# A change to a kernel

A Trainium2 kernel in Tile for eight cores. Each change is traced through the code before it is run; then its result is given, and at the end why.

## The inputs

From the reference program:

~~~python
kernel_name = 'mk_adaln_d1_jaxref_r8_3d26af'
~~~

The reference program's inputs, by name, type and shape, before any split over the cores:

~~~text
L0_attn_x: bfloat16 [32, 256, 128]
L0_attn_wq: bfloat16 [128, 8, 128]
L0_attn_wk: bfloat16 [128, 8, 128]
L0_attn_wv: bfloat16 [128, 8, 128]
L0_attn_wo: bfloat16 [8, 128, 128]
L0_ffn_Wr: bfloat16 [128, 8]
L0_ffn_br: bfloat16 [8]
L0_ffn_W1: bfloat16 [8, 128, 512]
L0_ffn_b1: bfloat16 [8, 512]
L0_ffn_W2: bfloat16 [8, 512, 128]
L0_ffn_b2: bfloat16 [8, 128]
L0_c: bfloat16 [32, 128]
L0_wmod: bfloat16 [128, 768]
~~~

## The kernel

This version passes the check below.

~~~python
import numpy as np
import ml_dtypes
import concourse.bass as bass
from concourse import mybir
BF = mybir.dt.bfloat16
F32 = mybir.dt.float32
ACT = mybir.ActivationFunctionType
ALU = mybir.AluOpType
AX = mybir.AxisListType
NB = 4
H = 8
EPS_LN = 1e-5
SAFE_HI, SAFE_LO = 1e25, 1e-25
EPS_QK = 128 * 1e-6
class Op:
    def __init__(self, eng, us, need=(), make=None, take=(), give=(), loose=False, small=0.0):
        self.eng, self.us, self.need, self.make, self.take, self.give, self.loose, self.small = eng, us, need, make, take, give, loose, small
class Planner:
    HOP = 0.22
    EASE = 0.02
    MULG = [0, 1, 0, 0, 0, 1, 0, 0]
    SQA = [0, 0, 0, 0, 0, 0, 1, 1]
    SQQ = [0, 0, 0, 0, 1, 1, 0, 1]
    MULG2 = [1, 0, 0, 1, 1, 1, 1, 1]
    CCG = [0, 0, 0, 1, 0, 0, 0, 0]
    OWA = [0, 1, 1, 0, 0, 0, 0, 0, 1, 0, 1, 1, 1, 0, 1, 1]
    HA = [1, 0, 0, 0]
    H2A = [0, 1, 1, 1]
    LATE = [0, 0, 1, 1]
    TICK, PHASE = 3.4133, 1.84
    PRIO = [-16, -7.8, 7.0, 35.6, -14.6, -14.5, -6.6, -2.7, 0.5, -5.4, -25.5, 8.4, -1.2, 3.7, 6.2, -19.5, -7.4, -4.6, -2.5, 12.4, 30.3, -6.5, -9.4, 15.5, -22.6, 4.8, -2.3, 6.2, -9.5, 2.4, 13.3, 2.4, 43.5, -0.6, 6.3, 2.5, 27.6, -16.5, -23.6, 6.8, 6.7, 13.2, -15.5, 1.6, 6.4, 45.5, -102.6, 27.3, 8.5, 12.6, 18.5, -46.6, 3.8, 4.7, 6.2, 11.5, 15.4, 66.3, -8.6, 8.5, 19.4, -56.7, -15.5, 11.6, 22.5, 36.4, 0.8, 8.7, 10.2, 14.5, -1.4, 6.4, 11.5, 1.4, -5.7, 5.5, 24.6, 5.5, 41.4, -22.2, 8.7, -7.8, 31.5, 2.4, 44.3, 5.4, 39.5, 21.4, 55.3, -16.5, 18.6, 2.5, 25.4, 0.8, 24.7, 35.2, 1.5, -8.6, -1.5, 10.4, -30.7, -23.5, 36.6, -10.5, 142.4, 4.8, 3.7, 47.2, 5.5, 0.4, 14.3, -53.1, 3.5, -4.8, 11.5, 11.2]
    CAP = {"bk": 5, "zz": 3, "raw": 5, "sq": 4, "cs": 2, "rot": 6, "rb": 4, "pt": 4, "ow": 2, "hid": 3}
    def __init__(self):
        self.free = {"P": 4.0, "A": 3.0, "V": 5.0, "G": 1.0}
        self.done = {"x0": (4.5, "X"), "x1": (6.5, "X"), "wv": (8.0, "X")}
        self.cols = {}
        self.back = {t: [(0.0, None)] * n for t, n in self.CAP.items()}
    def start(self, op):
        t = self.free[op.eng]
        for k in op.need:
            if k not in self.done:
                return None
            end, eng = self.done[k]
            t = max(t, end + (self.HOP if eng != op.eng else 0.0))
        for tag in set(op.take):
            n = op.take.count(tag)
            if len(self.back[tag]) < n:
                return None
            t = max(t, sorted(self.back[tag])[n - 1][0] + self.HOP)
        return t
    def pe(self, t, op):
        t += op.small
        left = (op.us - op.small) * 1950
        warm = lambda i: self.cols.get(i, 0) >= 3300
        while left > 1e-6:
            i = int((t + self.PHASE) // self.TICK)
            rate = 1200 if not warm(i - 1) else 1950 if warm(i - 2) else 2400
            n = min(left, max(1.0, ((i + 1) * self.TICK - self.PHASE - t) * rate))
            self.cols[i] = self.cols.get(i, 0) + n
            left -= n
            t += n / rate
        return t
    def run(self, threads):
        live = []
        for rank, g in threads:
            op = next(g, None)
            if op is not None:
                live.append([rank, g, op, None])
        while live:
            best = None
            for th in live:
                op = th[2]
                t = self.start(op)
                if t is not None and th[3] is not None and th[3][1] != op.eng:
                    t = max(t, th[3][0] + self.HOP)
                elif t is not None and th[3] is not None:
                    t = max(t, th[3][0])
                if t is not None and (best is None or t + self.EASE * th[0] < best[0]):
                    best = (t + self.EASE * th[0], t, th)
            assert best is not None, [(th[0], th[2].eng, th[2].need, th[2].take) for th in live]
            _, t, th = best
            op = th[2]
            end = self.pe(t, op) if op.eng == "P" else t + op.us
            self.free[op.eng] = end
            for tag in op.take:
                self.back[tag].sort()
                self.back[tag].pop(0)
            for tag in op.give:
                self.back[tag].append((end, None))
            try:
                th[2] = next(th[1])
                th[3] = (end, op.eng) if not th[2].loose else None
            except StopIteration:
                live.remove(th)
            if op.make is not None:
                self.done[op.make] = (end, op.eng)
def input_shard_spec():
    ax = ("core_a", "core_b", "hbm")
    return {"L0_attn_x": (ax, None, None), "L0_c": (ax, None)}
def _consts():
    pos = np.arange(256, dtype=np.float64)[None, :]
    freq = 1250.0 ** (-np.arange(64, dtype=np.float64) / 64)[:, None]
    rad = pos * freq
    cos = np.tile(np.cos(rad), (2, 1))
    sin = np.tile(np.sin(rad), (2, 1))
    ident = np.eye(128)
    i = np.arange(128)
    neg = np.where(i[None, :] < i[:, None], -1e30, 0.0)
    half = np.zeros((128, 2))
    half[:64, 0] = 1
    half[64:, 1] = 1
    ones = np.ones((128, 128))
    big = np.concatenate([cos, sin, ident, neg, ones, half], axis=1)
    sel = np.zeros((128, 4, 128))
    for k in range(4):
        for a in range(2):
            sel[2 * k + a, k, 64 * a : 64 * a + 64] = 1
    both = sel.reshape(128, 512)
    exact = np.zeros((128, 640))
    for h in range(4):
        exact[h, 128 * h : 128 * h + 128] = 1
    exact[:, 512:640] = np.where(i[None, :] > i[:, None], -1e30, 0.0)
    return [a.astype(ml_dtypes.bfloat16) for a in (big, both, exact)]
def kernel(tc, ins, outs):
    nc = tc.nc
    x_d, c_d = ins["L0_attn_x"], ins["L0_c"]
    out_d = outs[0]
    big_np, sel_np, exact_np = _consts()
    big_d = nc.inline_tensor(big_np, name="k_big")
    sel_d = nc.inline_tensor(sel_np, name="k_sel")
    exact_d = nc.inline_tensor(exact_np, name="k_exact")
    CW = big_np.shape[1]
    from contextlib import ExitStack
    with ExitStack() as es:
        cp = es.enter_context(tc.sbuf_pool(name="const", bufs=1))
        wp = es.enter_context(tc.sbuf_pool(name="work", bufs=2))
        pp = es.enter_context(tc.psum_pool(name="ps", bufs=1))
        def ps(name, dt=F32, tag="bk"):
            return pp.tile([128, 512 if dt == F32 else 1024], dt, name=name, tag=tag, bufs=Planner.CAP[tag])
        c_sb = cp.tile([4, 128], BF, name="c_sb")
        nc.sync.dma_start(out=c_sb[:], in_=c_d[:, :])
        big = cp.tile([128, CW], BF, name="big")
        nc.scalar.dma_start(out=big[:], in_=big_d[:, :])
        x_sb = cp.tile([128, 8, 128], BF, name="x_sb")
        xs = x_d[:, :, :].rearrange("b (p t) c -> p b (t c)", t=2)
        nc.sync.dma_start(out=x_sb[:, 0:2, :].rearrange("p (b t) c -> p b (t c)", t=2), in_=xs[:, 0:1])
        wmod = cp.tile([128, 768], BF, name="wmod")
        nc.sync.dma_start(out=wmod[:], in_=ins["L0_wmod"][:, :])
        wraw = cp.tile([128, 2, 1024], BF, name="wraw")
        nc.scalar.dma_start(out=wraw[:, 0, :], in_=ins["L0_attn_wq"][:, :, :].rearrange("m h d -> m (h d)"))
        nc.sync.dma_start(out=wraw[:, 1, :], in_=ins["L0_attn_wk"][:, :, :].rearrange("m h d -> m (h d)"))
        nc.sync.dma_start(out=x_sb[:, 2:8, :].rearrange("p (b t) c -> p b (t c)", t=2), in_=xs[:, 1:4])
        wv = cp.tile([128, 1024], BF, name="wv")
        nc.sync.dma_start(out=wv[:], in_=ins["L0_attn_wv"][:, :, :].rearrange("m h d -> m (h d)"))
        wo = cp.tile([128, 8, 128], BF, name="wo")
        nc.sync.dma_start(out=wo[:], in_=ins["L0_attn_wo"][:, :, :].rearrange("h d m -> d h m"))
        sel8 = cp.tile([128, 512], BF, name="sel8")
        nc.sync.dma_start(out=sel8[:], in_=sel_d[:, :])
        b1r = cp.tile([32, 128], BF, name="b1r")
        nc.sync.dma_start(out=b1r[:], in_=ins["L0_ffn_b1"][:, :].rearrange("e (t p) -> (e t) p", p=128))
        wr = cp.tile([128, 8], BF, name="wr")
        nc.sync.dma_start(out=wr[:], in_=ins["L0_ffn_Wr"][:, :])
        br = cp.tile([1, 8], BF, name="br")
        nc.sync.dma_start(out=br[:], in_=ins["L0_ffn_br"][None, :])
        b2 = cp.tile([8, 128], BF, name="b2")
        nc.sync.dma_start(out=b2[:], in_=ins["L0_ffn_b2"][:, :])
        w1 = cp.tile([128, 8, 512], BF, name="w1")
        w2 = cp.tile([128, 32, 128], BF, name="w2")
        w1_d = ins["L0_ffn_W1"][:, :, :].rearrange("e c f -> c e f")
        w2_d = ins["L0_ffn_W2"][:, :, :].rearrange("e (t p) c -> p (e t) c", p=128)
        for g in range(2):
            nc.sync.dma_start(out=w1[:, 4 * g : 4 * g + 4, :], in_=w1_d[:, 4 * g : 4 * g + 4, :])
            nc.sync.dma_start(out=w2[:, 16 * g : 16 * g + 16, :], in_=w2_d[:, 16 * g : 16 * g + 16, :])
        cos = big[:, 0:256]
        sin = big[:, 256:512]
        ident = big[:, 512:640]
        neg = big[:, 640:768]
        ones = big[:, 768:896]
        half = big[:, 896:898]
        eps_ln = cp.tile([128, 1], F32, name="eps_ln")
        nc.vector.memset(eps_ln[:], EPS_LN)
        eps_qk = cp.tile([128, 1], F32, name="eps_qk")
        nc.vector.memset(eps_qk[:], EPS_QK)
        NS = mybir.DependencyInfo(mybir.DependencyClass.NoSync, mybir.DependencyReason.DATA)
        phase = {"gate": None, "insts": [], "on": True}
        def act_t(*args, **kw):
            i = nc.scalar.activation(*args, **kw)
            if not phase["on"]:
                return i
            phase["insts"].append(i.ins)
            if phase["gate"] is not None:
                tc.add_manual_dep(i.ins, phase["gate"].name, NS, reason="table phase")
            return i
        def table_phase(name):
            g = nc.scalar.preload_act_table_set(name)
            for i in phase["insts"]:
                tc.add_manual_dep(g.ins, i.name, NS, reason="table phase")
            if phase["gate"] is not None:
                tc.add_manual_dep(g.ins, phase["gate"].name, NS, reason="table phase")
            phase["gate"], phase["insts"] = g.ins, []
        table_phase("natural_log_exp_and_others")
        psc = ps("psc", BF)
        nc.tensor.transpose(psc[:, 0:4], c_sb[:], ident[0:4, 0:4])
        th = cp.tile([128, 4], F32, name="th")
        nc.vector.tensor_scalar_max(th[:], psc[:, 0:4], -80.0)
        act_t(th[:], th[:], ACT.Exp, scale=-1.0)
        nc.vector.tensor_scalar_add(th[:], th[:], 1.0)
        nc.vector.reciprocal(th[:], th[:])
        sT = cp.tile([128, 4], BF, name="sT")
        nc.vector.tensor_tensor(sT[:], th[:], psc[:, 0:4], op=ALU.mult)
        psm = ps("psm")
        for j in range(6):
            nc.tensor.matmul(psm[:, 4 * j : 4 * j + 4], lhsT=wmod[:, 128 * j : 128 * j + 128], rhs=sT[:], start=True, stop=True)
        modT = cp.tile([128, 6, 4], F32, name="modT")
        nc.vector.tensor_copy(modT[:].rearrange("p a b -> p (a b)"), psm[:, 0:24])
        for j in (1, 4):
            nc.vector.tensor_scalar_add(modT[:, j, :], modT[:, j, :], 1.0)
        wqk = cp.tile([128, 2, 4, 2, 2, 64], BF, name="wqk")
        for s in range(2):
            src = wraw[:, s, :].rearrange("m (p a e f) -> m e p a f", p=4, a=2, e=2)
            for e in range(2):
                nc.vector.tensor_copy(wqk[:, s, :, e, :, :], src[:, e])
        wvo = cp.tile([128, 1024], BF, name="wvo")
        gate = cp.tile([128, 3, 4, 128], F32, name="gate")
        b1T = cp.tile([128, 32], F32, name="b1T")
        def setup2():
            yield Op("P", 0.5, need=["wv"], take=["bk"])
            psv = ps("psv", BF)
            for h in range(8):
                nc.tensor.transpose(psv[:, 128 * h : 128 * h + 128], wv[:, 128 * h : 128 * h + 128], ident)
            yield Op("V", 1.07, give=["bk"])
            wvT = cp.tile([128, 8, 128], BF, name="wvT")
            nc.vector.tensor_copy(wvT[:].rearrange("p h m -> p (h m)"), psv[:])
            for q in range(2):
                yield Op("P", 0.26, take=["bk"])
                psw = ps("psw")
                for i in range(4):
                    nc.tensor.matmul(psw[:, 128 * i : 128 * i + 128], lhsT=wvT[:, 4 * q + i, :], rhs=wo[:, 4 * q + i, :], start=True, stop=True)
                yield Op("A", 0.48, give=["bk"], make=("wvo", q))
                nc.scalar.copy(wvo[:, 512 * q : 512 * q + 512], psw[:])
        def setup3():
            yield Op("V", 0.7)
            g = cp.tile([128, 3, 4], F32, name="g_c")
            gn = cp.tile([128, 2, 4], F32, name="g_n")
            gm = cp.tile([128, 2, 4], F32, name="g_m")
            src = modT[:, 2:6:3, :]
            nc.vector.tensor_scalar_max(g[:, 0:2], src, 0.25)
            nc.vector.tensor_scalar_min(gn[:], src, -0.25)
            nc.vector.tensor_scalar(gm[:], src, 0.0, None, op0=ALU.is_ge)
            nc.vector.tensor_tensor(g[:, 0:2], g[:, 0:2], gn[:], op=ALU.subtract)
            nc.vector.tensor_tensor(g[:, 0:2], g[:, 0:2], gm[:], op=ALU.mult)
            nc.vector.tensor_tensor(g[:, 0:2], g[:, 0:2], gn[:], op=ALU.add)
            nc.vector.reciprocal(g[:, 2, :], g[:, 1, :])
            ghi = cp.tile([128, 3, 4], BF, name="g_hi")
            nc.vector.tensor_copy(ghi[:], g[:])
            glo = cp.tile([128, 3, 4], BF, name="g_lo")
            nc.vector.tensor_tensor(glo[:], g[:], ghi[:], op=ALU.subtract)
            for j in range(3):
                yield Op("P", 0.55, take=["bk"])
                psg = ps("psg")
                for b in range(4):
                    for n, part in enumerate((ghi, glo)):
                        nc.tensor.matmul(psg[:, b * 128 : b * 128 + 128], lhsT=part[:, j, b : b + 1].to_broadcast([128, 128]), rhs=ident, start=(n == 0), stop=(n == 1))
                yield Op("A", 0.48, give=["bk"], make=("gate", j))
                nc.scalar.copy(gate[:, j].rearrange("p b c -> p (b c)"), psg[:])
            yield Op("P", 0.1, take=["zz"])
            psb = ps("psb", BF, tag="zz")
            nc.tensor.transpose(psb[:, 0:32], b1r[:], ident[0:32, 0:32])
            yield Op("V", 0.1, give=["zz"], make="b1T")
            nc.vector.tensor_copy(b1T[:], psb[:, 0:32])
        def norm(src, b, name, newton=False):
            yield Op("V", 0.75)
            st = wp.tile([128, 2, 6], F32, name=name + "_st")
            ag = wp.tile([128, 2, 2], F32, name=name + "_ag")
            for t in range(2):
                nc.vector.bn_stats(st[:, t, :], src(t))
                nc.vector.bn_aggr(ag[:, t, :], st[:, t, :])
            ln = wp.tile([128, 2], F32, name=name + "_ln")
            rs = wp.tile([128, 2], F32, name=name + "_rs")
            if newton:
                yield from rsqrt_dve(rs[:], ag[:, :, 1], 2, EPS_LN)
            else:
                yield Op("A", 0.45)
                act_t(ln[:], ag[:, :, 1], ACT.Ln, bias=eps_ln[:])
                act_t(rs[:], ln[:], ACT.Exp, scale=-0.5)
            return ag, rs
        def norm_T(src, ag, rs, b, jscale, jbias, dst, name, make, act):
            yield Op("V", 0.48)
            xn = wp.tile([128, 2, 128], BF, name=name)
            for t in range(2):
                nc.vector.tensor_scalar(xn[:, t, :], src(t), ag[:, t, 0:1], rs[:, t : t + 1], op0=ALU.subtract, op1=ALU.mult)
            yield Op("P", 0.13, take=["zz"])
            pst = ps("psT", BF, tag="zz")
            for t in range(2):
                nc.tensor.transpose(pst[:, 128 * t : 128 * t + 128], xn[:, t, :], ident)
            yield Op("A" if act else "V", 0.3 if act else 0.38, give=["zz"], make=make)
            pst_t = pst[:, 0:256].rearrange("c (t p) -> c t p", t=2)
            if act:
                nc.scalar.activation(dst, pst_t, ACT.Identity, scale=modT[:, jscale, b : b + 1], bias=modT[:, jbias, b : b + 1])
            else:
                nc.vector.tensor_scalar(dst, pst_t, modT[:, jscale, b : b + 1], modT[:, jbias, b : b + 1], op0=ALU.mult, op1=ALU.add)
        def rsqrt_dve(dst, src, n, eps):
            I32 = mybir.dt.int32
            yield Op("V", 0.55)
            xe = wp.tile([128, n], F32, name="nw_x", tag="nw_x%d" % n)
            nc.vector.tensor_scalar_add(xe[:], src, eps)
            hb = wp.tile([128, n], I32, name="nw_h", tag="nw_h%d" % n)
            nc.vector.tensor_scalar(hb[:], xe[:].bitcast(I32), 1, None, op0=ALU.logical_shift_right)
            y = wp.tile([128, n], F32, name="nw_y", tag="nw_y%d" % n)
            nc.vector.tensor_scalar(y[:].bitcast(I32), hb[:], -1.0, float(0x5F3759DF), op0=ALU.mult, op1=ALU.add)
            t = wp.tile([128, n], F32, name="nw_t", tag="nw_t%d" % n)
            for k in range(2):
                yield Op("V", 0.6)
                nc.vector.tensor_tensor(t[:], y[:], y[:], op=ALU.mult)
                nc.vector.scalar_tensor_tensor(t[:], xe[:], -0.5, t[:], op0=ALU.mult, op1=ALU.mult)
                nc.vector.scalar_tensor_tensor(dst if k == 1 else y[:], t[:], 1.5, y[:], op0=ALU.add, op1=ALU.mult)
        x1 = cp.tile([128, 8, 128], F32, name="x1")
        x1r = cp.tile([128, 8, 128], F32, name="x1r")
        h2T = cp.tile([128, 4, 256], BF, name="h2T")
        wgt = cp.tile([128, 8, 8], F32, name="wgt")
        wgtT = cp.tile([8, 8, 128], BF, name="wgtT")
        S = {}
        rTs = [cp.tile([128, 256], BF, name="rT%d" % i) for i in range(2)]
        rls = cp.tile([128, 64], F32, name="rls")
        pt1s = [cp.tile([128, 2, 2, 256], BF, name="pt1_%d" % i) for i in range(4)]
        for rT_ in rTs:
            nc.gpsimd.memset(rT_[:], 0.0)
        for pt1 in pt1s:
            nc.gpsimd.memset(pt1[:, :, :, 0:128], 0.0)
        def stage_h(b):
            src = lambda t: x_sb[:, 2 * b + t, :]
            yield Op("V", 0.0, need=["x%d" % min(b, 1)] + ([("y", 1)] if b == 3 else []))
            ag, rs = yield from norm(src, b, "ln1")
            hT = wp.tile([128, 256], BF, name="hT", bufs=4)
            qk = wp.tile([128, 4, 2, 2, 256], BF, name="qk", bufs=3)
            v = wp.tile([128, 2, 8, 128], BF, name="v", bufs=3)
            S[b] = dict(hT=hT, qk=qk, v=v)
            yield from norm_T(src, ag, rs, b, 1, 0, hT[:].rearrange("c (p t) -> c t p", t=2), "xa", ("hT", b), Planner.HA[b])
        def t_proj(u, pl):
            b, hf = U[u]
            p = 2 * hf + pl
            R = S.setdefault((u, pl), {})
            pqs = []
            for s in range(2):
                yield Op("P", 0.26, need=[("hT", b)], take=["bk"])
                pq = ps("pq")
                pqs.append(pq)
                for e in range(2):
                    nc.tensor.matmul(pq[:, e * 256 : e * 256 + 256], lhsT=wqk[:, s, p, e].rearrange("m a f -> m (a f)"), rhs=S[b]["hT"][:], start=True, stop=True)
            for s in range(2):
                yield Op("A", 0.48, take=["raw"] if s == 0 else [], give=["bk"], make=("raw", u, pl, s))
                if s == 0:
                    R["raw"] = wp.tile([128, 2, 2, 256], BF, name="raw", bufs=5)
                nc.scalar.copy(R["raw"][:, s].rearrange("p e t -> p (e t)"), pqs[s][:])
        def t_sq(u, pl):
            R = S.setdefault((u, pl), {})
            act = Planner.SQQ[u]
            yield Op("A" if act else "G", 0.52 if act else 1.11, need=[("raw", u, pl, 0)], take=["sq"], make=("sq", u, pl, 0))
            raw = R["raw"]
            R["sq"] = sq = wp.tile([128, 2, 2, 256], BF, name="sq", bufs=4)
            if act:
                nc.scalar.activation(sq[:, 0].rearrange("p e t -> p (e t)"), raw[:, 0].rearrange("p e t -> p (e t)"), ACT.Square)
            else:
                nc.gpsimd.tensor_tensor(sq[:, 0], raw[:, 0], raw[:, 0], op=ALU.mult)
            act = Planner.SQA[u]
            yield Op("A" if act else "G", 0.52 if act else 1.11, need=[("raw", u, pl, 1)], make=("sq", u, pl, 1))
            if act:
                nc.scalar.activation(sq[:, 1].rearrange("p e t -> p (e t)"), raw[:, 1].rearrange("p e t -> p (e t)"), ACT.Square)
            else:
                nc.gpsimd.tensor_tensor(sq[:, 1], raw[:, 1], raw[:, 1], op=ALU.mult)
        def t_rope(u, pl):
            R = S.setdefault((u, pl), {})
            pool = pl == 1 and Planner.CCG[u]
            yield Op("G" if pool else "V", 2.07 if pool else 0.6, need=[("raw", u, pl, 0), ("raw", u, pl, 1)], take=["cs"], make=("cc", u, pl))
            rv = R["raw"][:].rearrange("p s e t -> p (s e) t")
            cc = wp.tile([128, 4, 256], BF, name="cc")
            ss = wp.tile([128, 4, 256], BF, name="ss")
            (nc.gpsimd if pool else nc.vector).tensor_tensor(cc[:], rv, cos.unsqueeze(1).to_broadcast([128, 4, 256]), op=ALU.mult)
            yield Op("V", 0.6, loose=True)
            nc.vector.tensor_tensor(ss[:], rv, sin.unsqueeze(1).to_broadcast([128, 4, 256]), op=ALU.mult)
            yield Op("V", 0.79, need=[("cc", u, pl)], take=["rot"], give=["cs", "raw"], make=("rot", u, pl))
            R["rot"] = rot = wp.tile([128, 2, 2, 256], BF, name="rot", bufs=6)
            c4 = cc[:].rearrange("p (s e) t -> p s e t", s=2)
            s4 = ss[:].rearrange("p (s e) t -> p s e t", s=2)
            nc.vector.tensor_tensor(rot[:, :, 0, :], c4[:, :, 0, :], s4[:, :, 1, :], op=ALU.subtract)
            nc.vector.tensor_tensor(rot[:, :, 1, :], c4[:, :, 1, :], s4[:, :, 0, :], op=ALU.add)
        def t_r(u):
            b, hf = U[u]
            for pl in range(2):
                yield Op("P", 0.18, small=0.18, need=[("sq", u, pl, 0), ("sq", u, pl, 1)], take=["zz"] if pl == 0 else [], give=["sq"])
                if pl == 0:
                    ssq = ps("ssq", tag="zz")
                sq = S[(u, pl)]["sq"]
                for t in range(2):
                    for s in range(2):
                        col = ((t * 2 + s) * 2 + pl) * 2
                        for e in range(2):
                            nc.tensor.matmul(ssq[:, col : col + 2], lhsT=sq[:, s, e, 128 * t : 128 * t + 128], rhs=half, start=(e == 0), stop=(e == 1))
            yield Op("A", 0.43, give=["zz"])
            r = wp.tile([128, 2, 8], BF, name="r")
            lnr = wp.tile([128, 16], F32, name="lnr")
            act_t(lnr[:], ssq[:, 0:16], ACT.Ln, bias=eps_qk[:])
            act_t(r[:].rearrange("p t k -> p (t k)"), lnr[:], ACT.Exp, scale=-0.5)
            yield Op("P", 0.13, take=["zz"])
            prt = ps("prt", BF, tag="zz")
            for t in range(2):
                nc.tensor.transpose(prt[0:8, 128 * t : 128 * t + 128], r[:, t], ident)
            yield Op("V", 0.2, need=[("prb", u - 2)] if u >= 2 else [], give=["zz"])
            rT = rTs[hf]
            nc.vector.tensor_copy(rT[0:8, :], prt[0:8, 0:256])
            rbs = []
            prbs = []
            for pl in range(2):
                yield Op("P", 0.26, take=["bk"], make=("prb", u) if pl == 1 else None)
                prb = ps("prb")
                prbs.append(prb)
                for s in range(2):
                    k = s * 2 + pl
                    nc.tensor.matmul(prb[:, 256 * s : 256 * s + 256], lhsT=sel8[:, 128 * k : 128 * k + 128], rhs=rT[:], start=True, stop=True)
            for pl in range(2):
                yield Op("A", 0.48, take=["rb"], give=["bk"], make=("rb", u, pl))
                rb = wp.tile([128, 2, 256], BF, name="rb", bufs=4)
                S[(u, pl)]["rb"] = rb
                nc.scalar.copy(rb[:].rearrange("p s t -> p (s t)"), prbs[pl][:])
        def t_mul(u, pl):
            b, hf = U[u]
            pool = (Planner.MULG2 if pl else Planner.MULG)[u]
            yield Op("G" if pool else "V", 2.07 if pool else 0.6, need=[("rb", u, pl), ("rot", u, pl)], give=["rb", "rot"], make=("qk", u, pl))
            eng = nc.gpsimd if pool else nc.vector
            R = S[(u, pl)]
            eng.tensor_tensor(S[b]["qk"][:, 2 * hf + pl], R["rot"][:], R["rb"][:].unsqueeze(2).to_broadcast([128, 2, 2, 256]), op=ALU.mult)
        def t_v(u):
            b, hf = U[u]
            for t in range(2):
                yield Op("P", 0.26, need=[("hT", b), ("wvo", hf)], take=["bk"], loose=True)
                pv = ps("pv")
                nc.tensor.matmul(pv[:], lhsT=S[b]["hT"][:, 128 * t : 128 * t + 128], rhs=wvo[:, 512 * hf : 512 * hf + 512], start=True, stop=True)
                yield Op("A", 0.48, give=["bk"], make=("v", u, t))
                nc.scalar.copy(S[b]["v"][:, t, 4 * hf : 4 * hf + 4].rearrange("p h m -> p (h m)"), pv[:])
        def qs(b, h, e, lo, hi):
            a = 64 * (h % 2)
            return S[b]["qk"][a : a + 64, h // 2, 0, e, lo:hi]
        def ks(b, h, e, lo, hi):
            a = 64 * (h % 2)
            return S[b]["qk"][a : a + 64, h // 2, 1, e, lo:hi]
        def add_max(us, exact, lo):
            sel4, mT = exact
            w = 256 - lo
            for i in range(2):
                for a in range(2):
                    h = 2 * i + a
                    nc.tensor.matmul(us[a][:, w * i : w * i + w], lhsT=sel4[:, 128 * h : 128 * h + 128], rhs=mT[:, lo:256], start=False, stop=False, skip_group_check=True)
        def stage_m(b, hf, ex):
            mask = ex[:, 512:640]
            mx = wp.tile([128, 2, 2, 2], BF, name="mx")
            for t in range(2):
                us = [ps("um") for a in range(2)]
                w = 128 * (t + 1)
                for a in range(2):
                    nc.tensor.matmul(
                        us[a][:, 0 : 2 * w].rearrange("p (k j) -> p k j", k=2)[:, :, w - 128 : w], lhsT=ident, rhs=mask.unsqueeze(1).to_broadcast([128, 2, 128]), start=True, stop=False, skip_group_check=True
                    )
                for e in range(2):
                    for i in range(2):
                        for a in range(2):
                            h = 4 * hf + 2 * i + a
                            nc.tensor.matmul(us[a][:, w * i : w * i + w], lhsT=qs(b, h, e, 128 * t, 128 * t + 128), rhs=ks(b, h, e, 0, w), start=False, stop=(e == 1), skip_group_check=True)
                for a in range(2):
                    nc.vector.tensor_reduce(mx[:, t, :, a], us[a][:, 0 : 2 * w].rearrange("p (k j) -> p k j", k=2), axis=AX.X, op=ALU.max, negate=True)
            pm = ps("pm", BF, tag="zz")
            for t in range(2):
                nc.tensor.transpose(pm[0:4, 128 * t : 128 * t + 128], mx[:, t].rearrange("p k a -> p (k a)"), ident)
            mT = wp.tile([4, 256], BF, name="mT")
            nc.vector.tensor_copy(mT[:], pm[0:4, 0:256])
            return ex[0:4, 0:512], mT
        def t_check():
            yield Op("V", 0.7, need=[("ow", 7, 0), ("ow", 7, 1)])
            hi = wp.tile([128, 1], F32, name="ck_hi")
            lo = wp.tile([128, 1], F32, name="ck_lo")
            nc.vector.tensor_reduce(hi[:], rls[:], axis=AX.X, op=ALU.max)
            nc.vector.tensor_reduce(lo[:], rls[:], axis=AX.X, op=ALU.min)
            nc.vector.tensor_scalar(hi[:], hi[:], SAFE_HI, None, op0=ALU.is_le)
            nc.vector.tensor_scalar(lo[:], lo[:], SAFE_LO, None, op0=ALU.is_ge)
            ok = wp.tile([128, 1], BF, name="ck_ok")
            nc.vector.tensor_tensor(ok[:], hi[:], lo[:], op=ALU.mult)
            yield Op("P", 0.03, small=0.03, take=["zz"])
            pc = ps("pc", tag="zz")
            nc.tensor.matmul(pc[:, 0:1], lhsT=ones, rhs=ok[:], start=True, stop=True)
            yield Op("V", 0.1, give=["zz"])
            cnt = wp.tile([128, 2], BF, name="ck_cnt")
            nc.vector.tensor_copy(cnt[:], pc[:, 0:1].to_broadcast([128, 2]))
            yield Op("G", 6.0)
            with tc.collective(replica_groups=[list(range(8))], shared_outs=[flags[:]], sems=1) as cc:
                inc = cc.remote_dma_broadcast_einops(flags[:], cnt[:], remote_sem=cc.sems[0], repeat="R p f -> S p R f")
                cc.wait_inc(cc.sems[0], inc, acquire=[flags[:]])
            yield Op("V", 0.3)
            least = wp.tile([128, 1], F32, name="ck_least")
            nc.vector.tensor_reduce(least[:], flags[:, :, 0], axis=AX.X, op=ALU.min)
            nc.vector.tensor_scalar(bad[:], least[:], 127.5, None, op0=ALU.is_lt)
        def t_x(u, ex=None):
            b, hf = U[u]
            pt1 = pt1s[u % 4]
            need = [("qk", u, 0), ("qk", u, 1)] + ([("y", u - 4)] if u >= 4 else [])
            if ex is not None:
                yield Op("P", 2.0, need=need, take=["bk", "bk"])
                exact = stage_m(b, hf, ex)
                yield Op("V", 0.1, give=["bk", "bk"])
            for blk in range(2):
                lo, n = 128 * blk, 256 - 128 * blk
                yield Op("P", 0.85 - 0.3 * blk, need=need, take=["bk", "bk"], loose=True)
                us = [ps("w%d" % blk) for a in range(2)]
                for a in range(2):
                    dst = us[a][:, 0 : 2 * n].rearrange("p (k j) -> p k j", k=2)[:, :, 0:128]
                    nc.tensor.matmul(dst, lhsT=ident, rhs=neg.unsqueeze(1).to_broadcast([128, 2, 128]), start=True, stop=False, skip_group_check=True)
                if ex is not None:
                    add_max(us, exact, lo)
                for e in range(2):
                    for i in range(2):
                        for a in range(2):
                            h = 4 * hf + 2 * i + a
                            nc.tensor.matmul(us[a][:, n * i : n * i + n], lhsT=ks(b, h, e, lo, lo + 128), rhs=qs(b, h, e, lo, 256), start=False, stop=(e == 1), skip_group_check=True)
                for a in range(2):
                    yield Op("A", 0.48 - 0.21 * blk, take=["pt"] if blk + a == 0 else [], give=["bk"], make=("x", u) if blk + a == 2 else None)
                    if blk + a == 0:
                        pt0 = wp.tile([128, 2, 2, 256], BF, name="pt0", bufs=4)
                        S[b][("pt", hf)] = (pt0, pt1)
                    dst = pt0[:, :, a, :] if blk == 0 else pt1[:, :, a, 128:256]
                    act_t(dst, us[a][:, 0 : 2 * n].rearrange("p (k j) -> p k j", k=2), ACT.Exp)
        def t_y(u):
            b, hf = U[u]
            pls = []
            for t in range(2):
                yield Op("P", 0.72, small=0.19, need=[("x", u), ("v", u, 0), ("v", u, 1)] + ([("ow", u - 1, 0)] if hf else []), take=["bk", "bk"] + (["ow"] if t + hf == 0 else []), give=["pt"] if t == 1 else [], make=("y", u) if t == 1 else None, loose=True)
                v = S[b]["v"]
                pt0, pt1 = S[b][("pt", hf)]
                if t + hf == 0:
                    S[b]["ow"] = [wp.tile([128, 8, 128], BF, name="ow", bufs=4) for _ in range(2)]
                js = [(pt0[:, :, :, t:256:2], 0), (pt1[:, :, :, t:256:2], 1)]
                pl = ps("pl")
                po = ps("po")
                pls.append((pl, po))
                for i in range(4):
                    for n, (pt, jt) in enumerate(js):
                        nc.tensor.matmul(pl[:, i : i + 1], lhsT=pt[:, i // 2, i % 2, :], rhs=ones[:, 0:1], start=(n == 0), stop=(n == len(js) - 1))
                for i in range(4):
                    for n, (pt, jt) in enumerate(js):
                        nc.tensor.matmul(po[:, 128 * i : 128 * i + 128], lhsT=pt[:, i // 2, i % 2, :], rhs=v[:, jt, 4 * hf + i, :], start=(n == 0), stop=(n == len(js) - 1))
                act = Planner.OWA[2 * u + t]
                yield Op("V", 0.09 if act else 0.72, give=["bk"] if act else ["bk", "bk"], make=None if act else ("ow", u, t))
                rl = rls[:, 16 * b + 8 * hf + 4 * t : 16 * b + 8 * hf + 4 * t + 4]
                nc.vector.reciprocal(rl, pl[:, 0:4])
                if act:
                    yield Op("A", 1.04, give=["bk"], make=("ow", u, t))
                    for i in range(4):
                        nc.scalar.activation(S[b]["ow"][t][:, 4 * hf + i], po[:, 128 * i : 128 * i + 128], ACT.Copy, scale=rl[:, i : i + 1])
                    continue
                nc.vector.tensor_tensor(
                    S[b]["ow"][t][:, 4 * hf : 4 * hf + 4], po[:].rearrange("p (h m) -> p h m", h=4), rl.unsqueeze(2).to_broadcast([128, 4, 128]), op=ALU.mult
                )
        def t_fin(b, late=False):
            yield Op("P", 1.05, need=[("ow", 2 * b, 0), ("ow", 2 * b, 1), ("ow", 2 * b + 1, 0), ("ow", 2 * b + 1, 1)], take=["bk"], give=["ow"])
            ows = S[b]["ow"]
            pa = ps("pa")
            for t in range(2):
                for h in range(8):
                    nc.tensor.matmul(pa[:, 128 * t : 128 * t + 128], lhsT=ident, rhs=ows[t][:, h, :], start=(h == 0), stop=(h == 7))
            yield Op("V", 0.34, need=[("gate", 0)], give=["bk"])
            tmp = wp.tile([128, 2, 128], F32, name="atmp")
            nc.vector.tensor_tensor(tmp[:], pa[:, 0:256].rearrange("p (t c) -> p t c", t=2), gate[:, 0, b, :].unsqueeze(1).to_broadcast([128, 2, 128]), op=ALU.mult)
            yield Op("V", 0.45, make=("x1", b))
            nc.vector.tensor_tensor(x1[:, 2 * b : 2 * b + 2, :], tmp[:], x_sb[:, 2 * b : 2 * b + 2, :], op=ALU.add)
            src = lambda t: x1[:, 2 * b + t, :]
            ag, rs = yield from norm(src, b, "ln2", late)
            yield from norm_T(src, ag, rs, b, 4, 3, h2T[:, b, :].rearrange("c (t p) -> c t p", t=2), "xz", ("h2T", b), Planner.H2A[b])
            yield Op("P", 0.28, take=["zz"])
            plg = ps("plg", tag="zz")
            for t in range(2):
                nc.tensor.matmul(plg[:, 8 * t : 8 * t + 8], lhsT=h2T[:, b, 128 * t : 128 * t + 128], rhs=wr[:], start=True, stop=False)
                nc.tensor.matmul(plg[:, 8 * t : 8 * t + 8], lhsT=ones[0:1, :], rhs=br[:], start=False, stop=True)
            yield Op("V", 0.08, give=["zz"])
            lg = wp.tile([128, 2, 8], F32, name="lg", bufs=4)
            nc.vector.tensor_copy(lg[:].rearrange("p t e -> p (t e)"), plg[:, 0:16])
            yield from t_z(b, lg, late)
        def t_x1r(b):
            yield Op("G", 0.68, need=[("x1", b), ("gate", 2)], make=("x1r", b))
            nc.gpsimd.tensor_tensor(x1r[:, 2 * b : 2 * b + 2, :], x1[:, 2 * b : 2 * b + 2, :], gate[:, 2, b, :].unsqueeze(1).to_broadcast([128, 2, 128]), op=ALU.mult)
        def t_z(b, lg, tanh=False):
            def expo(t):
                f = t[:].rearrange("p t e -> p (t e)")
                yield Op("A", 0.11)
                if not tanh:
                    act_t(f, f, ACT.Exp)
                    return
                act_t(f, f, ACT.Tanh, scale=0.5)
                yield Op("V", 0.65)
                den = wp.tile([128, 16], F32, name="den")
                nc.vector.tensor_scalar(den[:], f, -1.0, 1.0, op0=ALU.mult, op1=ALU.add)
                nc.vector.reciprocal(den[:], den[:])
                nc.vector.scalar_tensor_tensor(f, f, 1.0, den[:], op0=ALU.add, op1=ALU.mult)
            yield Op("V", 0.5)
            top = wp.tile([128, 2, 8], F32, name="top")
            for t in range(2):
                nc.vector.max(top[:, t, :], lg[:, t, :])
            bc = lambda a: a.to_broadcast([128, 2, 8])
            ex = wp.tile([128, 2, 8], F32, name="ex")
            nc.vector.tensor_tensor(ex[:], lg[:], bc(top[:, :, 0:1]), op=ALU.subtract)
            mk = wp.tile([128, 2, 8], F32, name="mk")
            nc.vector.tensor_tensor(mk[:], lg[:], bc(top[:, :, 1:2]), op=ALU.is_ge)
            yield from expo(ex)
            yield Op("V", 0.6)
            sm = wp.tile([128, 2, 1], F32, name="sm")
            nc.vector.tensor_reduce(sm[:].rearrange("p t o -> p (t o)"), ex[:], axis=AX.X, op=ALU.add)
            nc.vector.reciprocal(sm[:], sm[:])
            ex2 = wp.tile([128, 2, 8], F32, name="ex2")
            nc.vector.scalar_tensor_tensor(ex2[:], ex[:], -1.0, bc(sm[:]), op0=ALU.add, op1=ALU.mult)
            yield from expo(ex2)
            yield Op("V", 1.0, make=("wgt", b))
            nc.vector.tensor_tensor(ex2[:], ex2[:], mk[:], op=ALU.mult)
            sm2 = wp.tile([128, 2, 1], F32, name="sm2")
            nc.vector.tensor_reduce(sm2[:].rearrange("p t o -> p (t o)"), ex2[:], axis=AX.X, op=ALU.add)
            nc.vector.reciprocal(sm2[:], sm2[:])
            wslc = wgt[:, 2 * b : 2 * b + 2, :]
            nc.vector.tensor_tensor(wslc, ex2[:], bc(sm2[:]), op=ALU.mult)
            wb = wp.tile([128, 2, 8], BF, name="wb")
            nc.vector.tensor_copy(wb[:], wslc)
            yield Op("P", 0.13, take=["zz"])
            pw = ps("pw", BF, tag="zz")
            for t in range(2):
                nc.tensor.transpose(pw[0:8, 128 * t : 128 * t + 128], wb[:, t, :], ident)
            yield Op("V", 0.2, give=["zz"], make=("wgtT", b))
            nc.vector.tensor_copy(wgtT[:, 2 * b : 2 * b + 2, :].rearrange("p t k -> p (t k)"), pw[0:8, 0:256])
        def t_hid(g):
            rhs = h2T[:, 2 * g : 2 * g + 2, :].rearrange("p b t -> p (b t)")
            phs = []
            def gelu():
                e, f, b, ph = phs.pop(0)
                n = 512 if b is None else 256
                yield Op("A", 0.57 if b is None else 0.3, need=[("ph", g, e, f, b)], loose=True, take=["hid"] if f == 0 and not b else [], give=["bk"], make=("hid", g, e, b) if f == 3 else None)
                if f == 0 and not b:
                    S[("hid", g, e)] = wp.tile([128, 4, 512], BF, name="hid", bufs=3)
                lo = 256 * (b or 0)
                act_t(S[("hid", g, e)][:, f, lo : lo + n], ph[:, 0:n], ACT.Gelu, bias=b1T[:, 4 * e + f : 4 * e + f + 1])
            for e, b in [(e, None) for e in range(7)] + [(7, 0), (7, 1)]:
                for f in range(4):
                    cols = rhs if b is None else rhs[:, 256 * b : 256 * b + 256]
                    n = 512 if b is None else 256
                    yield Op("P", 0.26 if b is None else 0.13, need=["gelu", "b1T", ("h2T", 2 * g), ("h2T", 2 * g + 1)], take=["bk"], make=("ph", g, e, f, b), loose=True)
                    ph = ps("ph")
                    nc.tensor.matmul(ph[:, 0:n], lhsT=w1[:, e, 128 * f : 128 * f + 128], rhs=cols, start=True, stop=True)
                    phs.append((e, f, b, ph))
                    if len(phs) > 1:
                        yield from gelu()
            yield from gelu()
        def t_out(g):
            b0 = 2 * g
            yield Op("P", 0.26, need=[("wgtT", b0), ("wgtT", b0 + 1)] + (["b2w"] if g else ["gelu"]), take=["bk"])
            pb = ps("pb")
            for k in range(4):
                nc.tensor.matmul(pb[:, 128 * k : 128 * k + 128], lhsT=wgtT[:, 4 * g + k, :], rhs=b2[:], start=True, stop=True)
            yield Op("V", 0.6, need=[("x1r", b0), ("x1r", b0 + 1)], give=["bk"])
            acc = wp.tile([128, 4, 128], F32, name="acc")
            nc.vector.tensor_tensor(acc[:], pb[:].rearrange("p (k c) -> p k c", k=4), x1r[:, 4 * g : 4 * g + 4, :], op=ALU.add)
            obs = []
            for e in range(8):
                for b in range(2):
                    yield Op("P", 0.53, need=[("hid", g, e, b if e == 7 else None)], take=["bk"], give=["hid"] if b == 1 else [], make="b2w" if (g, e, b) == (0, 6, 1) else None, loose=True)
                    py = ps("py")
                    hid = S[("hid", g, e)]
                    for t in range(2 * b, 2 * b + 2):
                        for f in range(4):
                            nc.tensor.matmul(py[:, 128 * t : 128 * t + 128], lhsT=hid[:, f, 128 * t : 128 * t + 128], rhs=w2[:, 4 * e + f, :], start=(f == 0), stop=(f == 3))
                    yield Op("V", 0.53, give=["bk"])
                    for k in range(2 * b, 2 * b + 2):
                        nc.vector.scalar_tensor_tensor(acc[:, k, :], py[:, 128 * k : 128 * k + 128], wgt[:, 4 * g + k, e : e + 1], acc[:, k, :], op0=ALU.mult, op1=ALU.add)
                    if e == 7:
                        yield Op("V", 0.34, need=[("gate", 1)], make=("ob", g, b))
                        ob = wp.tile([128, 2, 128], BF, name="ob")
                        nc.vector.tensor_tensor(ob[:], acc[:, 2 * b : 2 * b + 2, :], gate[:, 1, b0 + b, :].unsqueeze(1).to_broadcast([128, 2, 128]), op=ALU.mult)
                        obs.append(ob)
            yield Op("G", 0.1)
            send(b0, obs)
        flags = cp.tile([128, 8, 2], BF, name="flags")
        bad = cp.tile([128, 1], mybir.dt.int32, name="bad")
        every = cp.tile([128, 4, 8, 256], BF, name="every")
        def send(b0, obs):
            dst = every[:, b0 : b0 + 2]
            od = out_d[:, :, :].rearrange("(r b) (p t) c -> b p r (t c)", r=8, t=2)
            with tc.collective(replica_groups=[list(range(8))], shared_outs=[dst], sems=2) as cc:
                incs = [
                    cc.remote_dma_broadcast_einops(every[:, b0 + i], obs[i][:].rearrange("p t c -> p (t c)"), remote_sem=cc.sems[i], repeat="R p f -> S p R f")
                    for i in range(2)
                ]
                for i in range(2):
                    cc.wait_inc(cc.sems[i], incs[i], acquire=[every[:, b0 + i]])
                    nc.sync.dma_start(out=od[b0 + i], in_=every[:, b0 + i])
        U = [(b, hf) for b in range(4) for hf in range(2)]
        def t_gelu():
            yield Op("A", 1.3, need=[("x", 7)] + [("wgt", b) for b in range(4) if not Planner.LATE[b]], make="gelu")
            if phase["on"]:
                table_phase("gelu_and_others")
        def all_threads(ex=None):
            th = [stage_h(0), setup2(), setup3(), t_check()]
            for u in range(8):
                for pl in range(2):
                    th += [t_proj(u, pl), t_sq(u, pl), t_rope(u, pl), t_mul(u, pl)]
                th += [t_r(u), t_v(u), t_x(u, ex), t_y(u)]
                if u % 2:
                    th += [t_fin(u // 2, late=Planner.LATE[u // 2] and ex is None), t_x1r(u // 2)]
                elif u < 6:
                    th += [stage_h(u // 2 + 1)]
            th += [t_gelu(), t_hid(0), t_out(0), t_hid(1), t_out(1)]
            return [p for n, p in enumerate(zip(Planner.PRIO, th)) if ex is None or n not in (1, 2, 3)]
        E = mybir.EngineType
        with tc.manual_schedule(engines={E.PE, E.Activation, E.DVE, E.Pool}):
            Planner().run(all_threads())
        unsafe = nc.values_load(bad[0:1, 0:1], min_val=0, max_val=1, skip_runtime_bounds_check_because="a comparison gives 0 or 1")
        with tc.If(unsafe > 0, preferred_fallthrough_block=False):
            phase["on"] = False
            ex = wp.tile([128, 640], BF, name="ex_c")
            nc.sync.dma_start(out=ex[:], in_=exact_d[:, :])
            again = Planner()
            for k in [("wvo", 0), ("wvo", 1), ("gate", 0), ("gate", 1), ("gate", 2), "b1T"]:
                again.done[k] = (0.0, "A")
            again.run(all_threads(ex))
~~~

## The check

Each version is built for the chip and then run in the instruction-level simulator with its race detector on. The run must end, and the outputs must be finite and agree with the reference within bounds. A version can fail by a data race, a semaphore race, a deadlock, NaN or inf, wrong values, a read of memory that it has not written, or a refusal by the build. The simulator fills memory that was never written with NaN and refuses most reads of bytes that still belong to an earlier tile. Tile gives a tile its slot at its first write; tiles of one tag take their slots in the order in which the code first writes them, while other ready work may be reordered; a deadlock over slots is found when the kernel is built.

## Change 1, to the kernel above

~~~diff
--- before.py
+++ after.py
@@ -18,17 +18,17 @@
 class Planner:
     HOP = 0.22
     EASE = 0.02
-    MULG = [0, 1, 0, 0, 0, 1, 0, 0]
-    SQA = [0, 0, 0, 0, 0, 0, 1, 1]
-    SQQ = [0, 0, 0, 0, 1, 1, 0, 1]
-    MULG2 = [1, 0, 0, 1, 1, 1, 1, 1]
-    CCG = [0, 0, 0, 1, 0, 0, 0, 0]
-    OWA = [0, 1, 1, 0, 0, 0, 0, 0, 1, 0, 1, 1, 1, 0, 1, 1]
-    HA = [1, 0, 0, 0]
-    H2A = [0, 1, 1, 1]
+    MULG = [1, 1, 0, 0, 0, 1, 0, 1]
+    SQA = [0, 0, 0, 0, 0, 0, 1, 0]
+    SQQ = [0, 0, 0, 0, 1, 1, 0, 0]
+    MULG2 = [0, 0, 0, 1, 1, 0, 1, 1]
+    CCG = [0, 0, 0, 1, 1, 0, 0, 1]
+    OWA = [0, 1, 0, 0, 0, 0, 0, 0, 1, 1, 1, 0, 0, 1, 0, 1]
+    HA = [0, 0, 0, 0]
+    H2A = [1, 0, 0, 1]
     LATE = [0, 0, 1, 1]
     TICK, PHASE = 3.4133, 1.84
-    PRIO = [-16, -7.8, 7.0, 35.6, -14.6, -14.5, -6.6, -2.7, 0.5, -5.4, -25.5, 8.4, -1.2, 3.7, 6.2, -19.5, -7.4, -4.6, -2.5, 12.4, 30.3, -6.5, -9.4, 15.5, -22.6, 4.8, -2.3, 6.2, -9.5, 2.4, 13.3, 2.4, 43.5, -0.6, 6.3, 2.5, 27.6, -16.5, -23.6, 6.8, 6.7, 13.2, -15.5, 1.6, 6.4, 45.5, -102.6, 27.3, 8.5, 12.6, 18.5, -46.6, 3.8, 4.7, 6.2, 11.5, 15.4, 66.3, -8.6, 8.5, 19.4, -56.7, -15.5, 11.6, 22.5, 36.4, 0.8, 8.7, 10.2, 14.5, -1.4, 6.4, 11.5, 1.4, -5.7, 5.5, 24.6, 5.5, 41.4, -22.2, 8.7, -7.8, 31.5, 2.4, 44.3, 5.4, 39.5, 21.4, 55.3, -16.5, 18.6, 2.5, 25.4, 0.8, 24.7, 35.2, 1.5, -8.6, -1.5, 10.4, -30.7, -23.5, 36.6, -10.5, 142.4, 4.8, 3.7, 47.2, 5.5, 0.4, 14.3, -53.1, 3.5, -4.8, 11.5, 11.2]
+    PRIO = [-28, -32.8, 43.0, 243.6, -42.6, -864.5, -92.6, -190.7, -43.5, -345.4, 6.5, -146.6, -70.2, -43.3, -4.8, 41.5, -20.4, -16.6, -42.5, 15.4, -3.7, -33.5, -218.4, 8.5, 25.4, 6.8, -11.3, 25.2, 3.5, 33.4, -279.7, -22.6, -236.5, -478.6, 54.3, -12.5, -212.4, 48.5, -537.6, -8.2, -63.3, 14.2, 32.5, -7.4, -44.6, -32.5, -101.6, 50.3, 35.5, -34.4, 61.5, -221.6, 31.8, -34.3, 29.2, -4.5, 8.4, -351.7, 9.4, 12.5, 65.4, 93.3, -9.5, -42.4, 31.5, -194.6, 27.8, -12.3, -8.8, 20.5, 54.6, -21.6, 77.5, -358.6, -0.7, 45.5, -218.4, 57.5, -244.6, 19.8, 12.7, 27.2, 16.5, 38.4, -92.7, 30.4, 9.5, -33.6, 15.3, -432.5, -81.4, 37.5, -242.6, 16.8, 28.7, -42.8, 31.5, 15.4, 43.5, -33.6, 156.3, -77.5, 58.6, 50.5, 229.4, -7.2, 39.7, -661.8, 20.5, 36.4, 280.3, -230.1, 38.5, 36.2, 39.5, 41.2]
     CAP = {"bk": 5, "zz": 3, "raw": 5, "sq": 4, "cs": 2, "rot": 6, "rb": 4, "pt": 4, "ow": 2, "hid": 3}
     def __init__(self):
         self.free = {"P": 4.0, "A": 3.0, "V": 5.0, "G": 1.0}
~~~

### Trace

1. The diff has one hunk, inside `class Planner`.
   - `MULG`, `MULG2`: choose GpSimd or VectorE for the `t_mul` product written into `S[b]["qk"]`.
   - `SQQ`, `SQA`: choose ScalarE or GpSimd for the two halves of `sq`.
   - `CCG`: chooses GpSimd for `cc` at `pl == 1`, now for u = 3, 4, 7.
   - `OWA`: chooses ScalarE or VectorE for each normalised `ow` half.
   - `HA`, `H2A`: choose the engine of the last step of `norm_T`.
   - `PRIO`: 116 ranks, which change the order in which the threads emit. `CAP`, pool sizes, shapes and semaphores stay.

2. Do the lists still match their indices? `MULG`, `MULG2`, `SQA`, `SQQ` and `CCG` have 8 entries for u = 0..7. `OWA` has 16 for `2 * u + t`, at most 15. `HA` and `H2A` have 4. The threads are 4 + 8·(8 + 4) = 100, plus 4·2 for `t_fin`/`t_x1r`, 3 for `stage_h(1..3)` and 5 at the end: 116. `PRIO` runs from -28 to 41.2 and counts 116, so `zip(Planner.PRIO, th)` drops no thread. Index 5 (-864.5) is `t_sq(0,0)`, 107 (-661.8) is `t_x(7)`, and 115 (41.2) is `t_out(1)`.

3. Is each newly chosen engine legal? The GpSimd choices read `raw`, `cos`, `rot`, `rb` and write `cc`, `sq`, `qk`: all are `wp` or `cp` tiles in SBUF. The Trainium skill's PSUM page bars GpSimd from PSUM, and none of these operands is there. The choices that read PSUM (`pst`, `po`) switch only between ScalarE and VectorE. Both write bf16 SBUF, not PSUM. Each branch also has an older taker: `HA` 0 is b = 1..3 before, `CCG` 1 is u = 3. The arithmetic is equivalent: scale then bias on either engine, products of the same bf16 operands. Nothing alters the value beyond rounding.

4. Can the new order emit a read before its write? Most data reads are gated by names, not ranks. `t_mul` needs `("rb", u, pl)` and `("rot", u, pl)`; `t_x` needs `("qk", u, 0)` and `("qk", u, 1)`; `t_y` needs `("x", u)` and both `v`; `t_fin` needs all four `ow`. `start` returns None while a name is missing, so even rank -661.8 cannot lift `t_x(7)` above its two products. `gate`, `b1T`, `wvo` and `hT` have names too. `modT` and `wqk` are written before the planner starts.

5. Can a fixed buffer be overwritten too early? `rTs[hf]` is reused every second u, and the copy carries `need=[("prb", u - 2)]`. `pt1s[u % 4]` is reused after four, with `[("y", u - 4)]`. The zero rows of `rT` and zero halves of `pt1` are memset once and later writes avoid them. `rls`, `wgt`, `x1` and `h2T` have disjoint slices by b. Those guards are independent of rank.

6. Slots of the larger tags. `qk` and `v` have 3 buffers for four b. `stage_h(3)` needs `("y",1)`; `y(1)` needs `("ow",0,0)`, hence follows `y(0)`'s first half, and both `x(0)` and `x(1)` are done. `v` of b = 0 has one more reader, the second half of `y(0)`: `make=("y",1)` comes only at t = 1 of u = 1, and b = 3's first `v` write is a whole `stage_h` later. `hT` has four buffers for four b. Does `pt` starve `t_x` while it holds two `bk`? `x(u)` with u ≥ 4 follows `y(u-4)`, so each class mod 4 holds at most one, and 4 slots are enough.

7. `ow`: could b = 2 and b = 3 hold both pairs while b = 1 waits? `x(6)` needs `y(2)`, so `y(6)` follows `y(2)`. b = 1 has its pair before b = 3 asks. No cycle there.

8. `raw` is the weakest count. `t_rope`'s third op gives `raw` back, yet `t_sq` also reads it. With u = 5, pl = 0, rope has -358.6 and sq 77.5, so rope can go first and the planner can count a slot as free early. Does this close a cycle? It needs a sixth `raw` first write on ScalarE ahead of that square on the same queue, with five others unreleased. The later writers include u = 5, pl = 1 and the four of b = 3, which wait for `stage_h(3)` at rank 54.6 and for `("y",1)`. A rank of 77.5 is 77.5·0.02 = 1.55 us of handicap, about three ScalarE copies. Six live tiles in that span are unlikely, but the printed lines do not exclude them.

9. Can the planner run out of movable threads? Each `t_proj` holds two `bk` while waiting for `raw`. A stall of this kind would need five `raw`, six `rot` and five `bk` all held with `t_r` shut out. Only 12 projections exist before b = 3, and `t_r` competes for each freed `bk` at ranks such as -70.2, -8.2 and 6.8. It would have to lose repeatedly; possible, not shown.

10. Tags outside `CAP` with two buffers: `ln1_*`, `xa`, `r`, `ex`, `top`, `wb`. A cycle needs three users alive. For `stage_h`, ranks -28, -20.4, -7.4 keep h0 ahead, and its `x0` is ready at 4.5 against 6.5 for `x1`. For `t_fin`, ranks 33.4, 8.4, 38.4, 36.4 follow their `ow` names. Overlap of two is expected, three is not.

11. Activation tables: `t_gelu` needs `("x",7)` and `wgt` of b = 0, 1; `LATE` is unchanged, so b = 2, 3 stay on Newton and Tanh. The Trainium skill says a load is normally placed before each activation that needs one, so a different order costs time rather than values. `t_check` at 243.6 comes about 4.9 us later, still on every core in the same order, and `bad` is read after the planner ends.

12. The fallback under `tc.If` uses the same ranks minus threads 1, 2, 3; their names are preset in `again.done`. It lies outside `manual_schedule`, so a reader that is ready may move ahead of a waiting slot.

13. Weighing: data order is mostly held by `need`, engine choices are legal, and indices fit. The riskiest access is the reuse of `raw` after an early give while `t_sq(5,0)` still reads it. The arrival gate `[("y", 1)] if b == 3` delays only the later writers of b = 3. The forecast is a pass, with a slot deadlock as the residual risk.

Verdict before the run: it passes the check (chance of passing: 73 in 100).

### Result

The version deadlocked.

~~~text
concourse.bass_interp.DeadlockException: Deadlock detected!
Tile w0_3618 (needed by I-3620, InstMatmult from kernel.py::514) is waiting for a slot of tag 'bk' of pool 'ps' (bufs=5); all of that tag's slots are held by w0_3577, w0_3578, w0_3617, w1_3596, w1_3597.
Tile mT_3575 (needed by I-3576, InstTensorCopy from kernel.py::474) is waiting for a slot of tag 'mT' (without tag= or offset=, a tile's tag is its name) of pool 'work' (bufs=2); all of that tag's slots are held by mT_3488, mT_3537.
If the tiles on a line above must be live at the same time, raise bufs= for their tag or give some of them another tag.
Core 0, ins I-3581, InstMatmult from kernel.py::452 deadlocked waiting for instruction I-3576, InstTensorCopy from kernel.py::474 to complete in instruction I-3581
Core 0, ins I-3582, InstMatmult from kernel.py::452 deadlocked waiting for instruction I-3576, InstTensorCopy from kernel.py::474 to complete in instruction I-3582
Core 0, ins I-3583, InstMatmult from kernel.py::452 deadlocked waiting for instruction I-3581, InstMatmult from kernel.py::452 to start in instruction I-3583
Core 0, ins I-3584, InstMatmult from kernel.py::452 deadlocked waiting for instruction I-3582, InstMatmult from kernel.py::452 to start in instruction I-3584
Core 0, ins I-3585, InstMatmult from kernel.py::521 deadlocked waiting for instruction I-3581, InstMatmult from kernel.py::452 to start in instruction I-3585
Core 0, ins I-3585, InstMatmult from kernel.py::521 deadlocked waiting for instruction I-3583, InstMatmult from kernel.py::452 to start in instruction I-3585
Core 0, ins I-3586, InstMatmult from kernel.py::521 deadlocked waiting for instruction I-3584, InstMatmu
~~~

## Trying a fix

`mT_3575` waits while `mT_3488` and `mT_3537` hold both `mT` slots. Only `stage_m` makes this tile, so the fault is in the fallback. `add_max` reads it for `w0` and again for `w1`, ops that the planner may delay by rank. `w0_3577`, `w0_3578`, `w1_3596` and `w1_3597` likely belong to the unit of `mT_3575`; `w0_3617` and the waiting `w0_3618` likely belong to an older unit, whose `add_max` must still run to free its `mT`. That closes the cycle over five `bk`. The new `PRIO` interleaves three `t_x` threads; the message's last line is cut. The repair must cover every live `mT`: `("y", u - 4)` bounds them at four. `pm` is the same slip: it uses a `zz` slot that the planner does not count.

~~~diff
--- before.py
+++ after.py
@@ -471,5 +471,5 @@
             for t in range(2):
                 nc.tensor.transpose(pm[0:4, 128 * t : 128 * t + 128], mx[:, t].rearrange("p k a -> p (k a)"), ident)
-            mT = wp.tile([4, 256], BF, name="mT")
+            mT = wp.tile([4, 256], BF, name="mT", bufs=4)
             nc.vector.tensor_copy(mT[:], pm[0:4, 0:256])
             return ex[0:4, 0:512], mT
@@ -503,7 +503,7 @@
             need = [("qk", u, 0), ("qk", u, 1)] + ([("y", u - 4)] if u >= 4 else [])
             if ex is not None:
-                yield Op("P", 2.0, need=need, take=["bk", "bk"])
+                yield Op("P", 2.0, need=need, take=["bk", "bk", "zz"])
                 exact = stage_m(b, hf, ex)
-                yield Op("V", 0.1, give=["bk", "bk"])
+                yield Op("V", 0.1, give=["bk", "bk", "zz"])
             for blk in range(2):
                 lo, n = 128 * blk, 256 - 128 * blk
@@ -717,5 +717,5 @@
         with tc.If(unsafe > 0, preferred_fallthrough_block=False):
             phase["on"] = False
-            ex = wp.tile([128, 640], BF, name="ex_c")
+            ex = wp.tile([128, 640], BF, name="ex_c", bufs=1)
             nc.sync.dma_start(out=ex[:], in_=exact_d[:, :])
             again = Planner()
~~~

Before a fifth `mT` is written, all `add_max` readers of its class mod 4 stand in the code, so four slots close the cycle. Two more cost 1024 bytes per partition; `ex_c`, made once, gives back 1280 with one buffer. Counting `zz` for `pm` shifts the fallback order. The residual risk is another uncounted two-buffer tag, such as `r` or `ex`, or a stall of the planner; the main schedule is untouched. Chance of passing: 77 in 100.

The patched version passed the check.

The run confirms that the four changed lines, in three hunks, together pass the check; it does not test the `mT`, `zz`, `give` or `ex_c` line alone, and the patched version was not run on a chip. The patch cures the fault for the check, for 1024 more bytes of `mT`; the change stays whole. Counting `zz` adds order in the fallback. When any `mT` is written, its own class mod 4 has no reader left to emit, so at most three other users are unfinished; four slots break the cycle, they do not "close" it. Another place: `mT` in `CAP` with 2, untried.

## Why change 1 failed

The check states the rule: tiles of one tag are first written in code order. A tile keeps its slot until its accesses are done, so the buffers must cover the users whose last reader stands later in the code and cannot move ahead, as here, where every reader of `mT` writes a `bk` tile. With `mT` absent from `CAP`, `Planner.start` kept no such count. Before the change no edge protected the two buffers either; only the order that the old lists and ranks gave did.

On a chip. The build stops while the instructions are being ordered, so no program exists and nothing reaches a chip.

The trace in hindsight. Step 12 drew a false comfort from "It lies outside `manual_schedule`, so a reader that is ready may move ahead of a waiting slot." That freedom is real, but it could not help here: every reader of `mT` writes a `bk` tile, `bk` slots go in code order, tiles traced earlier held four of the five, and each pass needs two of them. Step 10 listed tags outside `CAP` but left out `mT`, and its "three is not" (expected) was never counted for the fallback. Step 6 asked about `t_x` slots only for `pt`; its bound of one user per class mod 4 is what makes four `mT` buffers enough. Step 13 named the reuse of `raw` as the riskiest access; the tags that ran out are `mT` and `bk`.

The printed code showed the danger: `name="mT"` in a pool with `bufs=2`, a `yield` between `stage_m` and the blocks, up to four `t_x` threads free to overlap, and `t_x(7)` moved from rank 47.2 to -661.8, a head start of about 13.2 us by `EASE`. Which u each `mT` belongs to the message does not name.

Step 11 gave 4.9 us as the delay of `t_check`; that is its whole handicap, and the increase from 35.6 is about 4.2 us. The early `raw` release of step 8 is not in the message, and the patched version passes with `t_rope` untouched.

To carry over. When a change reorders threads by rank, list for every path, the fallback too, the tiles that no `take` of the planner counts. For each whose last reader may stand after another writer of its tag, check that a `need` edge, a count or enough buffers covers the live users, above all where its reader first needs slots of a second tag.
